# Pacing of the row gathers that the GpSimd queue issues for each edge group

A Trainium2 kernel in raw Bass, reviewed for correctness before it was run.

## The reference

~~~python
import numpy as np
import jax
import jax.numpy as jnp
def _softmax(x, axis=-1):
    return jax.nn.softmax(x, axis=axis)
def _gelu(x):
    return jax.nn.gelu(x, approximate=True)
def _silu(x):
    return jax.nn.silu(x)
def _sigmoid(x):
    return jax.nn.sigmoid(x)
def _layernorm(x, axis=-1, eps=1e-05):
    m = jnp.mean(x, axis=axis, keepdims=True)
    v = jnp.var(x, axis=axis, keepdims=True)
    return (x - m) / jnp.sqrt(v + eps)
def _scatter_add(tgt, idx, src, axis=0):
    return tgt.at[idx].add(src)
def _segment_sum(src, seg, n):
    return jax.ops.segment_sum(src, seg, n)
kernel_name = 'mk_gps_d1_gnn_r32_48c606'
def setup_inputs(seed: int=0):
    np.random.seed(seed)
    _w = jnp.asarray
    def _rec_inputs():
        import jax
        import jax.numpy as jnp
        _gk = jax.random.key(seed)
        x = -0.0003713 + 1 * jax.random.normal(jax.random.fold_in(_gk, 1), (3125, 256), jnp.float32)
        src = jax.random.randint(jax.random.fold_in(_gk, 2), (50000,), 0, 3125, jnp.int32)
        dst = jax.random.randint(jax.random.fold_in(_gk, 3), (50000,), 0, 3125, jnp.int32)
        _o = jnp.argsort(dst, stable=True)
        src = src[_o]
        dst = dst[_o]
        return (x, src, dst)
    x, src, dst = _rec_inputs()
    def _L0_gnn_setup():
        import jax, jax.numpy as jnp
        import numpy as np
        N = 50000
        E = 25000
        F_IN = 256
        K = 8
        F_OUT = 32
        NEG_SLOPE = 0.2
        key = jax.random.key(seed)
        k1, k2, k3, k4, k5, k6 = jax.random.split(key, 6)
        x = jax.random.normal(k1, (N, F_IN), dtype=jnp.float32)
        edge_index = jax.random.randint(k2, (2, E), 0, N, dtype=jnp.int64)
        W = jax.random.normal(k3, (F_IN, K * F_OUT), dtype=jnp.float32) * (2.0 / (F_IN + K * F_OUT)) ** 0.5
        b = jax.random.uniform(k4, (K * F_OUT,), dtype=jnp.float32)
        a_src = jax.random.normal(k5, (1, K, F_OUT), dtype=jnp.float32) * (2.0 / (K * F_OUT + 1)) ** 0.5
        a_trg = jax.random.normal(k6, (1, K, F_OUT), dtype=jnp.float32) * (2.0 / (K * F_OUT + 1)) ** 0.5
        return {'x': x, 'edge_index': edge_index, 'W': W, 'b': b, 'a_src': a_src, 'a_trg': a_trg}
    _L0_gnn_all = _L0_gnn_setup()
    _L0_gnn_in = {k: v for k, v in _L0_gnn_all.items() if k in ('W', 'b', 'a_src', 'a_trg')}
    del _L0_gnn_all
    def _L0_mix_setup():
        import jax, jax.numpy as jnp
        import numpy as np
        C_CURV = 1.0
        MIN_NORM = 1e-15
        BALL_EPS = 1e-05
        ATT_EPS = 1e-15
        DIM = 32
        def _norm(x):
            return jnp.clip(jnp.linalg.norm(x, axis=-1, keepdims=True), MIN_NORM)
        def proj(x, c):
            maxnorm = (1.0 - BALL_EPS) / jnp.sqrt(c)
            n = _norm(x)
            return jnp.where(n > maxnorm, x / n * maxnorm, x)
        def expmap0(u, c):
            sc = jnp.sqrt(c)
            n = _norm(u)
            return jnp.tanh(sc * n) * u / (sc * n)
        def logmap0(p, c):
            sc = jnp.sqrt(c)
            n = _norm(p)
            return jnp.arctanh(jnp.clip(sc * n, -1.0 + 1e-07, 1.0 - 1e-07)) * p / (sc * n)
        def mobius_add(x, y, c):
            x2 = jnp.sum(x * x, -1, keepdims=True)
            y2 = jnp.sum(y * y, -1, keepdims=True)
            xy = jnp.sum(x * y, -1, keepdims=True)
            num = (1 + 2 * c * xy + c * y2) * x + (1 - c * x2) * y
            den = 1 + 2 * c * xy + c * c * x2 * y2
            return num / jnp.clip(den, MIN_NORM)
        def conv1d(x, w, pad, groups=1):
            return jax.lax.conv_general_dilated(x, w, (1,), [(pad, pad)], dimension_numbers=('NCH', 'OIH', 'NCH'), feature_group_count=groups)
        def batchnorm(x, gamma, beta):
            mean = jnp.mean(x, axis=(0, 2), keepdims=True)
            var = jnp.var(x, axis=(0, 2), keepdims=True)
            xn = (x - mean) * jax.lax.rsqrt(var + 1e-05)
            return gamma[None, :, None] * xn + beta[None, :, None]
        def _reference_tuple_inner(x, w_qkv, bn_gamma, bn_beta, w_dw, w_pw, w_res, b_res):
            c = C_CURV
            h = logmap0(proj(x, c), c)
            h = jnp.transpose(h, (1, 2, 0))
            h = conv1d(h, w_qkv, pad=2)
            h = batchnorm(h, bn_gamma, bn_beta)
            h = jax.nn.relu(jnp.transpose(h, (2, 0, 1)))
            qkv = proj(expmap0(h, c), c)
            t = jnp.transpose(logmap0(proj(qkv, c), c), (1, 2, 0))
            s = conv1d(t, w_dw, pad=2, groups=t.shape[1])
            s = conv1d(s, w_pw, pad=0, groups=t.shape[1] // DIM)
            cat = jnp.concatenate([t, s], axis=1)
            ai = proj(expmap0(jnp.transpose(cat, (2, 0, 1)), c), c)
            t2 = logmap0(proj(ai, c), c)
            L, N, C2 = t2.shape
            g = C2 // (3 * DIM)
            qkv3 = jnp.transpose(t2, (1, 2, 0)).reshape(N, g, 3 * DIM, L)
            q, k, v = jnp.split(qkv3, 3, axis=2)
            q = jax.nn.relu(q)
            k = jax.nn.relu(k)
            vk = jnp.einsum('ngdl,ngel->ngde', v, k)
            out = jnp.einsum('ngde,ngdl->ngdl', vk, q)
            out = out / (jnp.sum(v, -1, keepdims=True) + ATT_EPS)
            out = jnp.transpose(out.reshape(N, g * DIM, L), (2, 0, 1))
            fx_h = proj(expmap0(out, c), c)
            ft = jnp.transpose(logmap0(proj(fx_h, c), c), (1, 2, 0))
            ft = conv1d(ft, w_res, pad=0) + b_res[None, :, None]
            fx = proj(expmap0(jnp.transpose(ft, (2, 0, 1)), c), c)
            residual = mobius_add(fx, x, c)
            return (fx, residual)
        key = jax.random.key(seed)
        ks = jax.random.split(key, 6)
        L, N, C, TD = (64, 16, 256, 256)
        x = jax.random.normal(ks[0], (L, N, C), jnp.float32) * 0.05
        w_qkv = jax.random.normal(ks[1], (3 * TD, C, 5), jnp.float32) / np.sqrt(C * 5)
        bn_gamma = jnp.ones((3 * TD,), jnp.float32)
        bn_beta = jnp.zeros((3 * TD,), jnp.float32)
        w_dw = jax.random.normal(ks[2], (3 * TD, 1, 5), jnp.float32) / np.sqrt(5.0)
        w_pw = jax.random.normal(ks[3], (3 * TD, DIM, 1), jnp.float32) / np.sqrt(DIM)
        w_res = jax.random.normal(ks[4], (C, 2 * TD, 1), jnp.float32) / np.sqrt(2 * TD)
        b_res = jnp.zeros((C,), jnp.float32)
        return {'x': x, 'w_qkv': w_qkv, 'bn_gamma': bn_gamma, 'bn_beta': bn_beta, 'w_dw': w_dw, 'w_pw': w_pw, 'w_res': w_res, 'b_res': b_res}
    _L0_mix_all = _L0_mix_setup()
    _L0_mix_in = {k: v for k, v in _L0_mix_all.items() if k in ('w_qkv', 'bn_gamma', 'bn_beta', 'w_dw', 'w_pw', 'w_res', 'b_res')}
    del _L0_mix_all
    def _L0_ffn_setup():
        import jax, jax.numpy as jnp
        import numpy as np
        BN_EPS = 0.001
        def _bn(h, g, b, m, v):
            return g * (h - m) * jax.lax.rsqrt(v + BN_EPS) + b
        key = jax.random.key(seed)
        ks = jax.random.split(key, 8)
        B, F, Df = (256, 64, 256)
        E, H, D = (8, 256, 256)
        s1 = 1.0 / np.sqrt(Df)
        s2 = 1.0 / np.sqrt(H)
        return {'x': jax.random.normal(ks[0], (B, F, Df), jnp.float32), 'Wr': jax.random.normal(ks[1], (Df, E), jnp.float32) * s1, 'br': jnp.zeros((E,), jnp.float32), 'W1': jax.random.normal(ks[2], (E, Df, H), jnp.float32) * s1, 'b1': jnp.zeros((E, H), jnp.float32), 'g1': jnp.ones((E, H), jnp.float32), 'be1': jnp.zeros((E, H), jnp.float32), 'm1': jnp.zeros((E, H), jnp.float32), 'v1': jnp.ones((E, H), jnp.float32), 'W2': jax.random.normal(ks[3], (E, H, H), jnp.float32) * s2, 'b2': jnp.zeros((E, H), jnp.float32), 'g2': jnp.ones((E, H), jnp.float32), 'be2': jnp.zeros((E, H), jnp.float32), 'm2': jnp.zeros((E, H), jnp.float32), 'v2': jnp.ones((E, H), jnp.float32), 'Wo': jax.random.normal(ks[4], (E, H, D), jnp.float32) * s2, 'bo': jnp.zeros((E, D), jnp.float32)}
    _L0_ffn_all = _L0_ffn_setup()
    _L0_ffn_in = {k: v for k, v in _L0_ffn_all.items() if k in ('Wr', 'br', 'W1', 'b1', 'g1', 'be1', 'm1', 'v1', 'W2', 'b2', 'g2', 'be2', 'm2', 'v2', 'Wo', 'bo')}
    del _L0_ffn_all
    return {'x': x, 'src': src, 'dst': dst, 'L0_gnn_W': _L0_gnn_in['W'], 'L0_gnn_b': _L0_gnn_in['b'], 'L0_gnn_a_src': _L0_gnn_in['a_src'], 'L0_gnn_a_trg': _L0_gnn_in['a_trg'], 'L0_mix_w_qkv': _L0_mix_in['w_qkv'], 'L0_mix_bn_gamma': _L0_mix_in['bn_gamma'], 'L0_mix_bn_beta': _L0_mix_in['bn_beta'], 'L0_mix_w_dw': _L0_mix_in['w_dw'], 'L0_mix_w_pw': _L0_mix_in['w_pw'], 'L0_mix_w_res': _L0_mix_in['w_res'], 'L0_mix_b_res': _L0_mix_in['b_res'], 'L0_ffn_Wr': _L0_ffn_in['Wr'], 'L0_ffn_br': _L0_ffn_in['br'], 'L0_ffn_W1': _L0_ffn_in['W1'], 'L0_ffn_b1': _L0_ffn_in['b1'], 'L0_ffn_g1': _L0_ffn_in['g1'], 'L0_ffn_be1': _L0_ffn_in['be1'], 'L0_ffn_m1': _L0_ffn_in['m1'], 'L0_ffn_v1': _L0_ffn_in['v1'], 'L0_ffn_W2': _L0_ffn_in['W2'], 'L0_ffn_b2': _L0_ffn_in['b2'], 'L0_ffn_g2': _L0_ffn_in['g2'], 'L0_ffn_be2': _L0_ffn_in['be2'], 'L0_ffn_m2': _L0_ffn_in['m2'], 'L0_ffn_v2': _L0_ffn_in['v2'], 'L0_ffn_Wo': _L0_ffn_in['Wo'], 'L0_ffn_bo': _L0_ffn_in['bo']}
def reference(x, src, dst, L0_gnn_W, L0_gnn_b, L0_gnn_a_src, L0_gnn_a_trg, L0_mix_w_qkv, L0_mix_bn_gamma, L0_mix_bn_beta, L0_mix_w_dw, L0_mix_w_pw, L0_mix_w_res, L0_mix_b_res, L0_ffn_Wr, L0_ffn_br, L0_ffn_W1, L0_ffn_b1, L0_ffn_g1, L0_ffn_be1, L0_ffn_m1, L0_ffn_v1, L0_ffn_W2, L0_ffn_b2, L0_ffn_g2, L0_ffn_be2, L0_ffn_m2, L0_ffn_v2, L0_ffn_Wo, L0_ffn_bo):
    import jax
    import jax.numpy as jnp
    def _L0_gnn_ref(x, edge_index, W, b, a_src, a_trg):
        import jax, jax.numpy as jnp
        import numpy as np
        N = 50000
        E = 25000
        F_IN = 256
        K = 8
        F_OUT = 32
        NEG_SLOPE = 0.2
        n = x.shape[0]
        loops = jnp.arange(n, dtype=edge_index.dtype)
        src = jnp.concatenate([edge_index[0], loops])
        trg = jnp.concatenate([edge_index[1], loops])
        h_prime = (x @ W + b).reshape(n, K, F_OUT)
        h_src = jnp.sum(h_prime * a_src, axis=2)
        h_trg = jnp.sum(h_prime * a_trg, axis=2)
        e = h_src[src] + h_trg[trg]
        e = jax.nn.leaky_relu(e, negative_slope=NEG_SLOPE)
        e = e - jnp.max(e)
        exp_e = jnp.exp(e)
        denom = jax.ops.segment_sum(exp_e, trg, num_segments=n)
        alpha = exp_e / (denom[trg] + 1e-10)
        msg = h_prime[src] * alpha[:, :, None]
        out = jax.ops.segment_sum(msg, trg, num_segments=n)
        return out.reshape(n, K * F_OUT)
    def _L0_mix_ref(x, w_qkv, bn_gamma, bn_beta, w_dw, w_pw, w_res, b_res):
        import jax, jax.numpy as jnp
        import numpy as np
        C_CURV = 1.0
        MIN_NORM = 1e-15
        BALL_EPS = 1e-05
        ATT_EPS = 1e-15
        DIM = 32
        def _norm(x):
            return jnp.clip(jnp.linalg.norm(x, axis=-1, keepdims=True), MIN_NORM)
        def proj(x, c):
            maxnorm = (1.0 - BALL_EPS) / jnp.sqrt(c)
            n = _norm(x)
            return jnp.where(n > maxnorm, x / n * maxnorm, x)
        def expmap0(u, c):
            sc = jnp.sqrt(c)
            n = _norm(u)
            return jnp.tanh(sc * n) * u / (sc * n)
        def logmap0(p, c):
            sc = jnp.sqrt(c)
            n = _norm(p)
            return jnp.arctanh(jnp.clip(sc * n, -1.0 + 1e-07, 1.0 - 1e-07)) * p / (sc * n)
        def mobius_add(x, y, c):
            x2 = jnp.sum(x * x, -1, keepdims=True)
            y2 = jnp.sum(y * y, -1, keepdims=True)
            xy = jnp.sum(x * y, -1, keepdims=True)
            num = (1 + 2 * c * xy + c * y2) * x + (1 - c * x2) * y
            den = 1 + 2 * c * xy + c * c * x2 * y2
            return num / jnp.clip(den, MIN_NORM)
        def conv1d(x, w, pad, groups=1):
            return jax.lax.conv_general_dilated(x, w, (1,), [(pad, pad)], dimension_numbers=('NCH', 'OIH', 'NCH'), feature_group_count=groups)
        def batchnorm(x, gamma, beta):
            mean = jnp.mean(x, axis=(0, 2), keepdims=True)
            var = jnp.var(x, axis=(0, 2), keepdims=True)
            xn = (x - mean) * jax.lax.rsqrt(var + 1e-05)
            return gamma[None, :, None] * xn + beta[None, :, None]
        def _reference_tuple_inner(x, w_qkv, bn_gamma, bn_beta, w_dw, w_pw, w_res, b_res):
            c = C_CURV
            h = logmap0(proj(x, c), c)
            h = jnp.transpose(h, (1, 2, 0))
            h = conv1d(h, w_qkv, pad=2)
            h = batchnorm(h, bn_gamma, bn_beta)
            h = jax.nn.relu(jnp.transpose(h, (2, 0, 1)))
            qkv = proj(expmap0(h, c), c)
            t = jnp.transpose(logmap0(proj(qkv, c), c), (1, 2, 0))
            s = conv1d(t, w_dw, pad=2, groups=t.shape[1])
            s = conv1d(s, w_pw, pad=0, groups=t.shape[1] // DIM)
            cat = jnp.concatenate([t, s], axis=1)
            ai = proj(expmap0(jnp.transpose(cat, (2, 0, 1)), c), c)
            t2 = logmap0(proj(ai, c), c)
            L, N, C2 = t2.shape
            g = C2 // (3 * DIM)
            qkv3 = jnp.transpose(t2, (1, 2, 0)).reshape(N, g, 3 * DIM, L)
            q, k, v = jnp.split(qkv3, 3, axis=2)
            q = jax.nn.relu(q)
            k = jax.nn.relu(k)
            vk = jnp.einsum('ngdl,ngel->ngde', v, k)
            out = jnp.einsum('ngde,ngdl->ngdl', vk, q)
            out = out / (jnp.sum(v, -1, keepdims=True) + ATT_EPS)
            out = jnp.transpose(out.reshape(N, g * DIM, L), (2, 0, 1))
            fx_h = proj(expmap0(out, c), c)
            ft = jnp.transpose(logmap0(proj(fx_h, c), c), (1, 2, 0))
            ft = conv1d(ft, w_res, pad=0) + b_res[None, :, None]
            fx = proj(expmap0(jnp.transpose(ft, (2, 0, 1)), c), c)
            residual = mobius_add(fx, x, c)
            return (fx, residual)
        return _reference_tuple_inner(x, w_qkv, bn_gamma, bn_beta, w_dw, w_pw, w_res, b_res)[0]
    def _L0_ffn_ref(x, Wr, br, W1, b1, g1, be1, m1, v1, W2, b2, g2, be2, m2, v2, Wo, bo):
        import jax, jax.numpy as jnp
        import numpy as np
        BN_EPS = 0.001
        def _bn(h, g, b, m, v):
            return g * (h - m) * jax.lax.rsqrt(v + BN_EPS) + b
        feat = jnp.mean(x, axis=0)
        w = jax.nn.softmax(feat @ Wr + br, axis=-1)
        h = jnp.einsum('bfd,edh->bfeh', x, W1) + b1
        h = jax.nn.relu(_bn(h, g1, be1, m1, v1))
        h = jnp.einsum('bfeh,ehk->bfek', h, W2) + b2
        h = jax.nn.relu(_bn(h, g2, be2, m2, v2))
        y = jnp.einsum('bfeh,ehd->bfed', h, Wo) + bo
        return jnp.einsum('bfed,fe->bfd', y, w)
    edge_index = jnp.stack([src, dst])
    xn = _layernorm(x, axis=-1)
    x = x + _L0_gnn_ref(xn, edge_index, L0_gnn_W, L0_gnn_b, L0_gnn_a_src, L0_gnn_a_trg) + _L0_mix_ref(xn[None], L0_mix_w_qkv, L0_mix_bn_gamma, L0_mix_bn_beta, L0_mix_w_dw, L0_mix_w_pw, L0_mix_w_res, L0_mix_b_res)[0]
    x = x + _L0_ffn_ref(_layernorm(x, axis=-1)[None], L0_ffn_Wr, L0_ffn_br, L0_ffn_W1, L0_ffn_b1, L0_ffn_g1, L0_ffn_be1, L0_ffn_m1, L0_ffn_v1, L0_ffn_W2, L0_ffn_b2, L0_ffn_g2, L0_ffn_be2, L0_ffn_m2, L0_ffn_v2, L0_ffn_Wo, L0_ffn_bo)[0]
    return x
_drawn_inputs = setup_inputs
def setup_inputs(seed=0):
    import zlib
    import numpy as np
    out = dict(_drawn_inputs(seed))
    spreads = {'L0_mix_bn_gamma': (1.0, 0.6),
     'L0_mix_bn_beta': (0.0, 0.562),
     'L0_mix_b_res': (0.0, 0.43),
     'L0_ffn_br': (0.0, 0.1),
     'L0_ffn_b1': (0.0, 0.381),
     'L0_ffn_g1': (1.0, 0.2),
     'L0_ffn_be1': (0.0, 0.376),
     'L0_ffn_m1': (0.0, 0.364),
     'L0_ffn_v1': (1.0, 0.6),
     'L0_ffn_b2': (0.0, 0.27),
     'L0_ffn_g2': (1.0, 0.2),
     'L0_ffn_be2': (0.0, 0.28),
     'L0_ffn_m2': (0.0, 0.28),
     'L0_ffn_v2': (1.0, 0.6),
     'L0_ffn_bo': (0.0, 0.1)}
    factors = {'L0_mix_w_dw': 8.0, 'L0_mix_w_pw': 8.0}
    for name, (base, spread) in spreads.items():
        noise = np.random.default_rng([zlib.crc32(name.encode()), seed]).standard_normal(out[name].shape)
        drawn = base * np.exp(spread * noise) if base else spread * noise
        out[name] = jnp.asarray(drawn.astype(out[name].dtype))
    for name, factor in factors.items():
        out[name] = (out[name] * factor).astype(out[name].dtype)
    return out
~~~

## The kernel before

This version passed the check below.

Parts that the change does not touch are left out, as marked.

~~~python
import math
from contextlib import ExitStack
import numpy as np
import concourse.bass as bass
from concourse import mybir
F32 = mybir.dt.float32
F32R = mybir.dt.float32r
BF16 = mybir.dt.bfloat16
I32 = mybir.dt.int32
I16 = mybir.dt.int16
ALU = mybir.AluOpType
ACT = mybir.ActivationFunctionType
AX = mybir.AxisListType
P = 128
N = 3125
E = 50000
F = 256
KC = F // P
H = 8
DH = F // H
NT = -(-N // P)
LASTN = N - (NT - 1) * P
NPAD = NT * P
HW = F + 2 * H
ROW = F + H
XP = F + 2
C2 = 768
MC = C2 // P
OC = 512
NX = 8
LN_EPS, BN_EPS, FBN_EPS, ATT_EPS, GAT_EPS = 1e-5, 1e-5, 1e-3, 1e-15, 1e-10
MIN_NORM = 1e-15
MAXNORM = float(np.float32(1.0 - 1e-5))
ATANH_MAX = math.atanh(MAXNORM)
SLOPE = 0.2
EC = 12
EG = EC * P
NG = -(-E // EG)
LASTE = E - (NG - 1) * EG
REST, PART = divmod(LASTE, P)
CHUNKS = [EC] * (NG - 1) + [-(-LASTE // P)]
TSHIFT = P.bit_length() - 1
PAD_DST = -1000000
SLOTS = 5
ROUNDS = 3 * -(-NT // 2)
EXPS = ROW
ROWC = 384
XT = 8
MIX0 = 2
LEAD = 2
PARTS = 3
XS = 12
BLOCKS = 7
BLOCK_TILES = [NT // BLOCKS + (i < NT % BLOCKS) for i in range(BLOCKS)]
FIRST_TILE = [sum(BLOCK_TILES[:b]) for b in range(BLOCKS)]
STEPS = [(e, i) for i in range(BLOCKS) for e in range(2)] + [(e, i) for e in range(2, NX) for i in range(BLOCKS)]
RAMP = 2 * BLOCKS
FIRST_STEP = {e: STEPS.index((e, 0)) for e in range(NX)}
LAST_STEP = {e: STEPS.index((e, BLOCKS - 1)) for e in range(NX)}
SPLIT = {FIRST_STEP[e] - 2 + m: (e, m) for e in range(2, NX) for m in range(3)}
HALVES = [[(t, min(2, FIRST_TILE[b] + BLOCK_TILES[b] - t)) for t in range(FIRST_TILE[b], FIRST_TILE[b] + BLOCK_TILES[b], 2)]
          for b in range(BLOCKS)]
NA = 16
PAIRS = [(t, min(2, NT - t)) for t in range(0, NT, 2)]
MAXB = 512
# ... lines 66 to 80 left out
def program(nc, a, out):
    with ExitStack() as ctx:
        def sb(name, shape, dt=F32):
            return ctx.enter_context(nc.sbuf_tensor(name, shape, dt))
        def sem(name):
            return ctx.enter_context(nc.semaphore(name))
        table = nc.dram_tensor("projected_rows", [NPAD, ROW], F32, kind="Internal").ap()
        ranges = nc.dram_tensor("group_ranges", [2 * NG], I32, kind="Internal").ap()
        firsts = nc.dram_tensor("group_firsts", [2 * NG], I32, kind="Internal").ap()
        dst16 = nc.dram_tensor("targets16", [NG * EG], I16, kind="Internal").ap()
        bank = [ctx.enter_context(nc.psum_tensor(f"bank{i}", [P, 512], F32)) for i in range(8)]
        b_q, b_k, b_v, b_o, b_z, b_hte = bank[:6]
        b_seg = bank[6:8]
        with ExitStack() as late:
            def late_sb(name, columns_, dt=F32R):
                return late.enter_context(nc.sbuf_tensor(name, [P, columns_], dt))
# ... lines 97 to 100 left out
            ew_all = late_sb("ew", 2 * 2 * 3 * KC * F)
            late_sb("under_slots", (SLOTS + 1) * EC * ROW - 2 * KC * NPAD - 2 * 2 * 3 * KC * F, F32)
            hid_all = [late_sb(f"hid{i}", KC * MAXB, F32) for i in range(2)]
            hil_all = [late_sb(f"hil{i}", KC * MAXB) for i in range(8)]
        FRH, FRL = (b[:, :].rearrange("p (k n) -> p k n", k=KC) for b in (frh_all, frl_all))
# ... lines 106 to 110 left out
        with ExitStack() as early_stack:
            def early_sb(name, columns_, dt=F32):
                return early_stack.enter_context(nc.sbuf_tensor(name, [P, columns_], dt))
# ... lines 114 to 118 left out
        FM = sb("feat_rows", [P, KC, NPAD])
        mixed = FM[:, :, :].rearrange("p c (t n) -> p t c n", n=P)
        ACC = sb("sums", [P, NT + 1, ROW])
        G = [sb(f"G{i}", [P, EC, ROW]) for i in range(SLOTS)]
# ... lines 123 to 126 left out
        U = sb("U", [P, 2, 3, OC])
# ... lines 128 to 131 left out
        TT = [b[:, 0:2 * MC * P].rearrange("p (c n) -> p c n", c=MC) for b in (tt_all, tt_odd)]
# ... lines 133 to 177 left out
        ablk = sb("ablk", [P, KC, 2 * H])
        sq3 = [sb(f"sq3{i}", [P, 3]) for i in range(2)]
        tiny = sb("tiny", [P, 24])
        epsr = [sb(f"epsr{i}", [P, 2]) for i in range(2)]
        lneps = sb("lneps", [P, 1])
        ksum = sb("ksum", [P, 16])
        wr = sb("wr", [P, KC, NX])
        wrh = sb("wrh", [P, KC, NX], F32R)
        wrl = sb("wrl", [P, KC, NX], F32R)
        brb = sb("brb", [P, NX])
        gred = sb("gred", [P, 4])
        fvec = sb("fvec", [P, 10, KC * NX])
        ftmp = sb("ftmp", [P, 2, KC * NX])
        faff = sb("faff", [P, 4, KC * NX])
        gate = sb("gate", [P, NT, NX])
        winv = sb("winv", [P, NT, H])
        uflat = U[:, :, :, :].rearrange("p a m n -> p (a m n)")
        early = uflat.bitcast(I32)
        dst_rows = early[0:NG, 0:EG]
        dst_l = early[:, EG:EG + NG * EC].rearrange("p (g c) -> p g c", c=EC)
        mod_l = early[:, EG + NG * EC:EG + 2 * NG * EC].rearrange("p (g c) -> p g c", c=EC)
        row_i = early[:, 2432:2432 + P]
        first_i = early[:, 2560:2560 + NG]
        firstm_i = early[:, 2560 + NG:2560 + 2 * NG]
        prod = uflat[:, 0:KC * C2].rearrange("p (k n) -> p k n", k=KC)
        xst = uflat[:, 0:XS * F].rearrange("p (t f) -> p t f", f=F)
        d16 = ohT[1][:, :].bitcast(I16)[0:NG, 0:EG]
        ohf = [oh[i][:, :, :].rearrange("p c w -> p (c w)") for i in range(2)]
        wx = ohf[0][:, 0:KC * HW].rearrange("p (k n) -> p k n", k=KC)
        hbias = ohf[0][:, KC * HW:(KC + 1) * HW]
        wT = ohf[1][:, 0:KC * F].rearrange("p (c n) -> p c n", c=KC)
        bcolb = ohf[1][:, KC * F:KC * F + 256].rearrange("p (c m) -> p c m", c=KC)
        row_f = ohf[1][:, 1024:1024 + P]
        wpw = oT[:, 0:MC * 32].rearrange("p (c o) -> p c o", c=MC)
        S = ohf[1][:, 0:2 * XP].rearrange("p (k n) -> p k n", k=KC)
        kbuf = [U[:, i, 0, :] for i in range(2)]
        vbuf = [U[:, i, 1, :] for i in range(2)]
        qbuf = [U[:, i, 2, :] for i in range(2)]
        nspill = exr[:, :, :].rearrange("p t h -> p (t h)").bitcast(BF16)
        spill = [junk[:, :].bitcast(BF16)[:, i * 512:(i + 1) * 512] for i in range(2)]
        bo4 = wres[:, :, :].rearrange("p c f -> p (c f)")
        gT = ip[:, 1:3, :].rearrange("p c n -> p (c n)")
        names = ("rstd f0 inv_f0 n2 n t0 t1 t2 fsq no2 rs nf2 ff scale nb").split()
        nd = {k: nodes[:, i, :] for i, k in enumerate(names)}
        s = {}
        for names_ in (
            "x_pad x_last w_in w_mix w_ffn edge_fill edges idn consts",
            "vchain achain gchain rsq_in rsq_out",
            "wa_ready wa_mm wx_ready rng_ready rng_out rng_in d16_ready d16_out",
            "xs_ready tr_done fs_ready proj_mm hp_ready tout",
            "cm_in cm_tr cm_red cm_mm exs_in exs_out k_mm shifted cov_mm s_copied",
            "sw_mm prod_ready var_mm baff_ready acc_init",
            "z_mm z_evac u_mm u_evac fsq_ready qk_ready eps_ready",
            "o_ready o_tr oT_ready r_mm mixed_ready no2_ready",
            "dstb_free win_tmp win_ready hte_ready z_part z_done zl_ready exp_done msg_ready",
            "seg_ready acc_done g_free xoT xhte xoh xseg",
            "ft_ready nf2_ready th_in th_out m_ready faff_in faff_out wr_hi wr_lo",
            "mx_tr mx_red mx_mm winv_ready weighed rstd_in rstd_out xs2_in xs2_ready tr2_done",
            "frh_ready frl_ready lg_mm sm_in sm_out gates gt_tr gt_ready bo_clear bo_in bo_mm x2b",
            "w_hi w_lo h1_mm h1_r h1_hi h1_lo h2_mm h2_r h2_hi h2_lo y_mm y_add out_done",
        ):
            s.update({k: sem(k) for k in names_.split()})
        x_part = [sem(f"x_part{i}") for i in range((NT - 1) // XT)]
        gath = [sem(f"gath{i}") for i in range(SLOTS)]
        dstl = [sem(f"dstl{i}") for i in range(2)]
        x_back = [sem(f"x_back{i}") for i in range(XS)]
        w_raw = [sem(f"w_raw{i}") for i in range(2)]
        def exps(par, chunks=EC):
            return b_seg[par][:, EXPS:EXPS + chunks * H].rearrange("p (c h) -> p c h", c=chunks)
        def rounds_of(t):
            if t == -1:
                return (0,), (1, 2)
            first_ = 3 * (t // 2 + 1)
            both = ((first_,), (first_ + 1,)) if t % 2 == 0 else ((first_ + 2,), ())
            return tuple(tuple(r for r in slot if r < ROUNDS) for slot in both)
        def round_of(r):
            pair, part = divmod(r, 3)
            start = 2 * pair * P
            return pair, range(2 * part, 2 * part + 2), start, min(2 * P, NPAD - start)
        def tiles_of(b):
            return range(FIRST_TILE[b], FIRST_TILE[b] + BLOCK_TILES[b])
        def outputs_of(b):
            for j in range(-(-columns(b) // P)):
                size = min(P, columns(b) - j * P)
                yield j, slice(j * P, j * P + size), bank[4 + j // 2][0:size, (j % 2) * F:(j % 2 + 1) * F]
        block = ctx.enter_context(nc.Block())
        @block.sync
        def _(sp):
            sp.wait_ge(s["x_pad"], 1)
            full = (NT - 1) * P
            for part, t in zip(x_part, range(0, NT - 1, XT)):
                sp.dma_start(x_in[:, t:t + XT, 0:F], a["x"][t * P:(t + XT) * P, :].rearrange("(t p) f -> p t f", p=P)).then_inc(part, 16)
            sp.dma_start(x_in[0:LASTN, NT - 1, 0:F], a["x"][full:N, :]).then_inc(s["x_last"], 16)
            for dst, src in (
                (wx[:, :, 0:F], a["W"].rearrange("(k p) n -> p k n", p=P)),
                (wT, a["WT"].rearrange("(c p) i -> p c i", p=P)),
                (acol[:, :], a["acol"]), (bcol[:, :], a["bcol"]),
                (hbias[:, 0:F], a["b"][None, :].broadcast_to([P, F])),
            ):
                sp.dma_start(dst, src).then_inc(s["w_in"], 16)
            sp.wait_ge(s["edge_fill"], 2)
            whole = (NG - 1) * EG
            sp.dma_start(dst_rows[0:NG - 1, :], a["dst"][0:whole].rearrange("(g e) -> g e", e=EG)).then_inc(s["edges"], 16)
            sp.dma_start(dst_rows[NG - 1:NG, 0:LASTE], a["dst"][whole:E][None, :]).then_inc(s["edges"], 16)
            sp.dma_start(dst_rows[NG - 1:NG, LASTE:EG], a["dst"][whole:whole + EG - LASTE][None, :]).then_inc(s["edges"], 16)
            for buf, lay, flat in ((src_l, "src_l", "src"), (dst_l, "dst_l", "dst")):
                sp.dma_start(buf[:, 0:NG - 1, :], a[lay]).then_inc(s["edges"], 16)
                sp.dma_start(buf[:, NG - 1, 0:REST], a[flat + "_t"]).then_inc(s["edges"], 16)
                sp.dma_start(buf[0:PART, NG - 1, REST:REST + 1], a[flat][whole + REST * P:E][:, None]).then_inc(s["edges"], 16)
            for dst, src in (
                (wqkv, a["wqkv"].rearrange("(k p) n -> p k n", p=P)),
                (wpw, a["wpw"]), (mixvec[:, :, :], a["mixvec"]),
                (wres[:, :, :], a["wres"].rearrange("(c p) n -> p c n", p=P)),
                (bres[:, :], a["b_res"][None, :].broadcast_to([P, F])),
            ):
                sp.dma_start(dst, src).then_inc(s["w_mix"], 16)
            for dst, src in ((fvec[:, :, :], a["fvec"]), (wr[:, :, :], a["Wr"].rearrange("(k p) e -> p k e", p=P)),
                             (brb[:, :], a["br"][None, :].broadcast_to([P, NX]))):
                sp.dma_start(dst, src).then_inc(s["w_ffn"], 16)
            sp.wait_ge(s["rng_ready"], 1)
            sp.dma_start(ranges.rearrange("(g c) -> g c", c=2), rng_i[:, 0:2]).then_inc(s["rng_out"], 16)
            for c in range(2):
                sp.dma_start(firsts[c * NG:(c + 1) * NG][:, None], rng_i[:, 2 + c:3 + c]).then_inc(s["rng_out"], 16)
            sp.wait_ge(s["d16_ready"], 1)
            sp.dma_start(dst16.rearrange("(g e) -> g e", e=EG), d16).then_inc(s["d16_out"], 16)
            sp.wait_ge(s["rng_out"], 48)
            sp.dma_start(tab[:, :, :], ranges.rearrange("(a g c) -> a g c", a=1, c=2)).then_inc(s["rng_in"], 16)
            sp.dma_start(first_i, firsts[None, 0:NG].broadcast_to([P, NG])).then_inc(s["rng_in"], 16)
            sp.dma_start(firstm_i, firsts[None, NG:2 * NG].broadcast_to([P, NG])).then_inc(s["rng_in"], 16)
            def targets(g):
                edges = CHUNKS[g] * P
                need(sp, s["dstb_free"], g - 1)
                sp.dma_start(dstb[g % 2][:, 0:edges], dst16[g * EG:g * EG + edges][None, :].broadcast_to([P, edges])).then_inc(dstl[g % 2], 16)
            sp.wait_ge(s["d16_out"], 16)
            targets(0)
            targets(1)
            for t in range(NT):
                sp.wait_ge(s["hp_ready"], t + 1)
                sp.dma_start(table[t * P:(t + 1) * P, :], ACC[:, t, :]).then_inc(s["tout"], 16)
            def weights(e):
                for m, w in enumerate(("W1", "W2", "Wo")):
                    src = a[w][e:e + 1].rearrange("e (k p) f -> p (e k) f", p=P)
                    sp.dma_start(raw[e % 2][:, m], src).then_inc(w_raw[e % 2], 16)
            for g in range(2, NG):
                if g == NT + MIX0 + 4:
                    sp.wait_ge(s["o_tr"], NT)
                    sp.wait_ge(s["no2_ready"], NT)
                    for t in range(XS):
                        sp.dma_start(xst[:, t, :], a["x"][t * P:(t + 1) * P, :]).then_inc(x_back[t], 16)
                targets(g)
                if g == NT + MIX0 + 4:
                    sp.wait_ge(s["u_mm"], 3 * NT)
                    sp.wait_ge(s["z_mm"], ROUNDS)
                    weights(0)
                    weights(1)
            for t in range(XS, NT):
                sp.wait_ge(s["m_ready"], t - XS + 1)
                rows = min(P, N - t * P)
                sp.dma_start(xst[0:rows, t % XS, :], a["x"][t * P:t * P + rows, :]).then_inc(x_back[t % XS], 16)
            sp.wait_ge(s["bo_clear"], 1)
            for q in range(4):
                for j in range(4):
                    row = (q * 4 + j) * NX
                    sp.dma_start(bo4[row:row + NX, j * F:(j + 1) * F], a["bo"]).then_inc(s["bo_in"], 16)
            for e in range(2, NX):
                sp.wait_ge(s["w_hi"], 3 * (e - 1))
                sp.wait_ge(s["w_lo"], 3 * (e - 1))
                weights(e)
            full = (NX - 1) * BLOCKS
            for b in range(BLOCKS):
                sp.wait_ge(s["y_add"], full + b + 1)
                for t in tiles_of(b):
                    rows = min(P, N - t * P)
                    sp.dma_start(out[t * P:t * P + rows, :].rearrange("n (c f) -> n c f", c=KC), mixed[0:rows, t]).then_inc(s["out_done"], 16)
            sp.wait_ge(s["out_done"], 16 * NT)
        @block.gpsimd
        def _(pool):
            g = nc.gpsimd
            chain = Chain(pool, s["gchain"])
            g.memset(x_in[:, NT - 1, 0:F], 0.0).then_inc(s["x_pad"], 1)
            g.memset(src_l[:, NG - 1, :], 0).then_inc(s["edge_fill"], 1)
            g.memset(dst_l[:, NG - 1, :], PAD_DST).then_inc(s["edge_fill"], 1)
            g.memset(ones[:, :], 1.0).then_inc(s["consts"], 1)
            g.memset(ablk[:, :, :], 0.0).then_inc(s["consts"], 1)
            g.memset(ip[:, 1:MC + 1, :], 0.0).then_inc(s["consts"], 1)
            chain.link(g.memset(ident[:, :], 0.0))
            g.iota(row_i, pattern=[[1, P]], base=0, channel_multiplier=0).then_inc(s["consts"], 1)
            g.iota(col_i[:, :], pattern=[[0, 1]], base=0, channel_multiplier=1).then_inc(s["consts"], 1)
            g.affine_select(out=ident[:, :], in_=ident[:, :], compare_op=ALU.not_equal, fill=1.0, base=0,
                            pattern=[[-1, P]], channel_multiplier=1).then_inc(s["idn"], 1)
            g.memset(avg[:, :], 1.0 / P).then_inc(s["consts"], 1)
            g.memset(x_in[:, :, F:XP], 1.0).then_inc(s["consts"], 1)
            def gather(grp):
                slot, t = grp % SLOTS, grp - LEAD - MIX0
                need(pool, s["g_free"], grp - SLOTS + 1)
                if grp == 1:
                    pool.wait_ge(s["sw_mm"], 1)
                if grp == 2:
                    pool.wait_ge(s["var_mm"], 1)
                need(pool, s["hte_ready"], grp)
                for c in range(CHUNKS[grp]):
                    if c == 9 and 0 <= t < NT:
                        pool.wait_ge(s["u_mm"], 3 * t + 3)
                    g.indirect_dma_start(
                        out=G[slot][:, c, :], out_offset=None, in_=table[:, :],
                        in_offset=bass.IndirectOffsetOnAxis(ap=src_l[:, grp, c:c + 1], axis=0),
                    ).then_inc(gath[slot], 16)
            pool.wait_ge(s["edges"], 16 * 9)
            pool.wait_ge(s["tout"], 16 * NT)
            for grp in range(NG):
                gather(grp)
            pool.wait_ge(s["r_mm"], NT)
            g.memset(bo4, 0.0).then_inc(s["bo_clear"], 1)
        @block.scalar
        def _(act):
            A = nc.scalar
            chain = Chain(act, s["achain"])
            act.wait_ge(s["rsq_in"], 1)
            A.activation(nd["t0"], nd["t1"], ACT.Sqrt).then_inc(s["rsq_out"], 1)
            act.wait_ge(s["rsq_in"], 2)
            A.activation(nd["n"], nd["n2"], ACT.Sqrt).then_inc(s["rsq_out"], 1)
            act.wait_ge(s["rsq_in"], 3)
            A.activation(nd["t1"], nd["t0"], ACT.Ln).then_inc(s["rsq_out"], 1)
            act.preload_act_table_set("natural_log_exp_and_others")
            act.wait_ge(s["wa_mm"], 1)
            A.copy(wx[:, :, F:HW], b_z[:, 0:KC * 2 * H].rearrange("p (k h) -> p k h", k=KC)).then_inc(s["wx_ready"], 1)
            A.copy(hbias[:, F:HW], b_z[:, 64:64 + 2 * H]).then_inc(s["wx_ready"], 1)
            for t in range(NT):
                act.wait_ge(s["tr_done"], t + 1)
                A.copy(FM[:, :, t * P:(t + 1) * P], bank[t % 2][:, 0:F].rearrange("p (k n) -> p k n", k=KC)).then_inc(s["fs_ready"], 1)
            act.wait_ge(s["exs_in"], 1)
            A.activation(b_z[:, 0:NT * H].rearrange("p (t h) -> p t h", h=H), exr[:, :, :], ACT.Exp, bias=negc[:, 0:1]).then_inc(s["exs_out"], 1)
            act.wait_ge(s["cov_mm"], 1)
            for m in range(KC):
                A.copy(S[:, m, 0:F + 1], bank[m][:, 0:F + 1]).then_inc(s["s_copied"], 1)
            def exponentials(g):
                ch, par = CHUNKS[g], g % 2
                act.wait_ge(s["zl_ready"], g + 1)
                A.activation(G[g % SLOTS][:, 0:ch, F:ROW], zed[par][:, 0:ch, :], ACT.Exp, bias=negc[:, 0:1])
                if g >= 2:
                    act.wait_ge(s["acc_done"], g - 1)
                    act.wait_ge(s["g_free"], g - 1)
                A.activation(exps(par, ch), zed[par][:, 0:ch, :], ACT.Exp, bias=negc[:, 0:1]).then_inc(s["exp_done"], 1)
            def out_features(t):
                act.wait_ge(s["o_tr"], t + 1)
                A.copy(oT[:, :], b_o[:, :]).then_inc(s["oT_ready"], 1)
                A.activation(vbuf[t % 2], qbuf[t % 2], ACT.Square, accum_out=nd["no2"][:, t:t + 1]).then_inc(s["no2_ready"], 1)
            def squares(t):
                for m in range(3):
                    act.wait_ge(s["u_mm"], 3 * t + m + 1)
                    if m == 1:
                        A.activation(kbuf[t % 2], b_k[:, :], ACT.Relu)
                    need(act, s["u_evac"], 3 * t + m - 1)
                    A.activation(spill[(3 * t + m) % 2], bank[m][:, :], ACT.Square, accum_out=sq3[t % 2][:, m:m + 1]).then_inc(s["u_evac"], 1)
            def epsilon(t):
                e = epsr[t % 2]
                act.wait_ge(s["fsq_ready"], t + 1)
                need(act, s["no2_ready"], t - 1)
                chain.link(A.activation(e[:, 0:1], nd["fsq"][:, t:t + 1], ACT.Ln))
                chain.link(A.activation(e[:, 1:2], e[:, 0:1], ACT.Exp, scale=0.5, bias=lneps[:, 0:1]))
                A.activation(vbuf[t % 2], b_v[:, :], ACT.Identity, bias=e[:, 1:2]).then_inc(s["eps_ready"], 1)
            def batch_norm(r):
                pair, chunks, _, cols = round_of(r)
                act.wait_ge(s["z_mm"], r + 1)
                for i, c in enumerate(chunks):
                    ins = A.activation(TT[pair % 2][:, c, 0:cols], b_z[:, i * 256:i * 256 + cols], ACT.Relu,
                                       bias=baff[:, 1, c:c + 1], scale=baff[:, 0, c:c + 1])
                ins.then_inc(s["z_evac"], 1)
            def mixed_out(t):
                act.wait_ge(s["r_mm"], t + 1)
                A.copy(mixed[:, t], b_o[:, 0:F].rearrange("p (c n) -> p c n", c=KC)).then_inc(s["mixed_ready"], 1)
            def norms(t):
                act.wait_ge(s["ft_ready"], t + 1)
                need(act, s["nf2_ready"], t)
                A.activation(nspill[:, 0:F].rearrange("p (c n) -> p c n", c=KC), mixed[:, t], ACT.Square,
                             accum_out=nd["nf2"][:, t:t + 1]).then_inc(s["nf2_ready"], 1)
            def split_weights(e, m):
                ends = ("h1_mm", KC), ("h2_mm", KC), ("y_mm", 1)
                act.wait_ge(w_raw[e % 2], 48 * (e // 2 + 1))
                if e < 2:
                    act.wait_ge(s["g_free"], NG - 3)
                else:
                    act.wait_ge(s[ends[m][0]], ends[m][1] * (LAST_STEP[e - 2] + 1))
                A.copy(ew[:, e % 2, 0, m], raw[e % 2][:, m]).then_inc(s["w_hi"], 1)
            def scale_in(tiles):
                chain.link(A.activation(nd["t1"][:, tiles], nd["t0"][:, tiles], ACT.Ln))
                A.activation(nd["rs"][:, tiles], nd["t1"][:, tiles], ACT.Exp, scale=-0.5).then_inc(s["rsq_out"], 1)
            exponentials(0)
            act.wait_ge(s["rsq_in"], 4)
            chain.link(A.activation(tiny[:, 12:18], tiny[:, 6:12], ACT.Ln))
            A.activation(tiny[:, 18:24], tiny[:, 12:18], ACT.Exp, scale=-0.5).then_inc(s["rsq_out"], 1)
            act.wait_ge(s["baff_ready"], 1)
            for g in range(NG):
                t = g - MIX0
                if 0 <= t - 1 < NT:
                    out_features(t - 1)
                if g + 1 < NG:
                    exponentials(g + 1)
                if 0 <= t < NT:
                    squares(t)
                    epsilon(t)
                early_rounds, late_rounds = rounds_of(t) if -1 <= t < NT else ((), ())
                for r in early_rounds:
                    batch_norm(r)
                if 0 <= t - 1 < NT:
                    mixed_out(t - 1)
                for r in late_rounds:
                    batch_norm(r)
                if g == NA + MIX0 + 1:
                    act.wait_ge(s["rsq_in"], 5)
                    scale_in(slice(0, NA))
                if NA + MIX0 + 2 <= g < NA + MIX0 + 2 + NA // 2:
                    for i in range(2):
                        norms(2 * (g - NA - MIX0 - 2) + i)
                if g == NT + MIX0:
                    act.wait_ge(s["rsq_in"], 6)
                    scale_in(slice(NA, NT))
                if g == NT + MIX0 + 1:
                    act.wait_ge(s["faff_in"], 1)
                    chain.link(A.activation(ftmp[:, :, :], fvec[:, 4:10:5, :], ACT.Ln))
                    A.activation(faff[:, 0:4:2, :], ftmp[:, :, :], ACT.Exp, scale=-0.5).then_inc(s["faff_out"], 1)
                    A.copy(wrh[:, :, :], wr[:, :, :]).then_inc(s["wr_hi"], 1)
                    for tt in range(NA, NT):
                        norms(tt)
                    act.wait_ge(s["th_in"], 1)
                    chain.link(A.activation(nd["t1"], nd["t0"], ACT.Ln))
                    A.activation(nd["ff"], nd["t1"], ACT.Exp, scale=-0.5).then_inc(s["rsq_out"], 1)
                if g == NT + MIX0 + 2:
                    act.wait_ge(s["th_in"], 2)
                    A.activation(nd["t1"], nd["n"], ACT.Tanh).then_inc(s["th_out"], 1)
                    act.preload_act_table_set("natural_log_exp_and_others")
                if g == NG - 2:
                    for e in range(2):
                        for m in range(3):
                            split_weights(e, m)
            def rstd(b):
                act.wait_ge(s["rstd_in"], b + 1)
                cols = slice(FIRST_TILE[b], FIRST_TILE[b] + BLOCK_TILES[b])
                chain.link(A.activation(nd["t2"][:, cols], nd["t1"][:, cols], ACT.Ln))
                A.activation(nd["rstd"][:, cols], nd["t2"][:, cols], ACT.Exp, scale=-0.5).then_inc(s["rstd_out"], 1)
            def norm2(b):
                act.wait_ge(s["xs2_in"], b + 1)
                for t in tiles_of(b):
                    A.activation(ACC[:, t, 0:F].rearrange("p (c n) -> p c n", c=KC), mixed[:, t], ACT.Identity,
                                 bias=nd["nb"][:, t:t + 1], scale=nd["rstd"][:, t:t + 1]).then_inc(s["xs2_ready"], 1)
            def features2(t, n, half):
                act.wait_ge(s["tr2_done"], t + n)
                A.copy(FRH[:, :, t * P:(t + n) * P].rearrange("p k (t n) -> p k t n", n=P),
                       bank[6 + half][:, 0:n * F].rearrange("p (t k n) -> p k t n", k=KC, n=P)).then_inc(s["frh_ready"], n)
            def softmax(b):
                act.wait_ge(s["sm_in"], b + 1)
                tiles = slice(FIRST_TILE[b], FIRST_TILE[b] + BLOCK_TILES[b])
                A.activation(gate[:, tiles, :], gate[:, tiles, :], ACT.Exp).then_inc(s["sm_out"], 1)
            def hidden(n, layer):
                (e, b), par = STEPS[n], n % 2
                cols = columns(b)
                mm, done, hi, lo = (s[f"h{layer + 1}_{x}"] for x in ("mm", "r", "hi", "lo"))
                for m in range(KC):
                    act.wait_ge(mm, n * KC + m + 1)
                    if m == 0:
                        need(act, lo, n)
                    j = e * KC + m
                    A.activation(hid[layer][:, m, 0:cols], bank[2 * layer + m][:, 0:cols], ACT.Relu, bias=faff[:, 2 * layer + 1, j:j + 1],
                                 scale=faff[:, 2 * layer, j:j + 1]).then_inc(done, 1)
                if layer == 0:
                    need(act, s["h2_mm"], (n - 1) * KC)
                else:
                    need(act, s["y_mm"], n - 1)
                act.wait_ge(done, n * KC + KC)
                A.copy(hidh[layer][par][:, :, 0:cols], hid[layer][:, :, 0:cols]).then_inc(hi, 1)
            def features_of(b):
                for half, (t, n) in enumerate(HALVES[b]):
                    features2(t, n, half)
            rstd(0)
            norm2(0)
            features_of(0)
            rstd(1)
            hidden(0, 0)
            norm2(1)
            softmax(0)
            total = NX * BLOCKS
            for n in range(total):
                b, odd = divmod(n, 2)
                if n + 1 < total:
                    hidden(n + 1, 0)
                if n in SPLIT:
                    split_weights(*SPLIT[n])
                if odd and b + 2 < BLOCKS:
                    rstd(b + 2)
                if odd and b + 1 < BLOCKS:
                    softmax(b + 1)
                hidden(n, 1)
                if not odd and b + 1 < BLOCKS:
                    features_of(b + 1)
                if odd and b + 2 < BLOCKS:
                    norm2(b + 2)
                if n == RAMP:
                    act.wait_ge(s["gt_tr"], 1)
                    A.copy(gT[:, 0:P], bank[6][:, 0:P])
                    A.copy(gT[0:NT * NX - P, P:2 * P], bank[6][0:NT * NX - P, P:2 * P]).then_inc(s["gt_ready"], 1)
        @block.tensor
        def _(pe):
            T = nc.tensor
            pe.wait_ge(s["wa_ready"], 2)
# ... lines 582 to 644 left out
            def per_edge(g):
                par, w = g % 2, PARTS * H
                for c in range(CHUNKS[g]):
                    ins = T.matmul(b_hte[:, c * w:(c + 1) * w], ohT[par][:, c * P:(c + 1) * P], hsel[par][:, :], start=True, stop=True)
                return ins
# ... lines 650 to 653 left out
            def sums_of(g):
                ch = CHUNKS[g]
                for c in range(ch):
                    ins = T.matmul(b_seg[g % 2][:, 0:ROW], oh[g % 2][:, c, :], G[g % SLOTS][:, c, :], start=(c == 0), stop=(c == ch - 1))
                return ins
            later = {}
# ... lines 660 to 849 left out
        def _(dve):
            V = nc.vector
# ... lines 852 to 992 left out
            def window(g):
# ... lines 994 to 998 left out
                dve.wait_ge(dstl[par], 16 * (g // 2 + 1))
                edges = CHUNKS[g] * P
                V.tensor_scalar(ohT[par][:, 0:edges], dstb[par][:, 0:edges], target[:, g:g + 1], None, ALU.is_equal)
                dve.wait_ge(s["win_tmp"], g + 1)
# ... lines 1003 to 1006 left out
            def scores(g):
                ch, par = CHUNKS[g], g % 2
                z = zed[par][:, 0:ch, :]
                dve.wait_ge(gath[g % SLOTS], sum(16 * CHUNKS[i] for i in range(g % SLOTS, g + 1, SLOTS)))
                dve.wait_ge(s["hte_ready"], g + 1)
                V.tensor_reduce(z, parts_of(ch), AX.X, ALU.add).then_inc(s["z_part"], 1)
                dve.wait_ge(s["z_part"], g + 1)
                V.tensor_tensor(z, z, G[g % SLOTS][:, 0:ch, F:ROW], ALU.add).then_inc(s["z_done"], 1)
                more = more_of[g]
                with dve.If(more > 0):
# ... lines 1017 to 1043 left out
            def messages(g):
                ch, par = CHUNKS[g], g % 2
                dve.wait_ge(s["exp_done"], g + 1)
                onehot(oh[par][:, 0:ch, :], key[:, g, 0:ch], par, ch)
                parts = [(P, slice(0, EC))] if ch == EC else [(P, slice(0, REST)), (PART, slice(REST, REST + 1))]
                for rows, cs in parts:
                    V.tensor_tensor(mxe[0:rows, cs, :], mxe[0:rows, cs, :], exps(par)[0:rows, cs, :], ALU.max)
                m3 = G[g % SLOTS][:, 0:ch, 0:F].rearrange("p c (h d) -> p c h d", h=H)
                V.tensor_tensor(m3, m3, exps(par, ch)[:, :, :, None].broadcast_to([P, ch, H, DH]), ALU.mult).then_inc(s["msg_ready"], 1)
            def accumulate(g, tile):
# ... lines 1054 to 1061 left out
            def collect(g):
                ch, par = CHUNKS[g], g % 2
                tile, more = tile_of.pop(g), more_of.pop(g)
                need(dve, s["acc_done"], g)
# ... lines 1066 to 1379 left out
def kernel(**inputs):
# ... lines 1381 to 1384 left out
    args = {k: nc.dram_tensor(f"in_{k}", v.shape, mybir.dt.from_np(v.dtype), kind="ExternalInput").ap() for k, v in arrays.items()}
    out = nc.dram_tensor("out", (N, F), F32, kind="ExternalOutput").ap()
# ... lines 1387 to 1390 left out
~~~

## The change

Each edge group fetches its projected rows from the DRAM table with up to twelve indirect DMAs into one of five slots. The change limits how many of these are outstanding: from the third chunk on, the queue waits on the slot's own completion semaphore before it issues the next gather, so about two are in flight at a time. The wait value is built from the chunks that earlier groups already landed in that slot (`landed`) plus the chunks of the present group. The data path, the slots and the consumer's wait stay as they were.

~~~diff
--- before.py
+++ after.py
@@ -374,11 +374,14 @@
                     pool.wait_ge(s["sw_mm"], 1)
                 if grp == 2:
                     pool.wait_ge(s["var_mm"], 1)
                 need(pool, s["hte_ready"], grp)
+                landed = sum(CHUNKS[i] for i in range(slot, grp, SLOTS))
                 for c in range(CHUNKS[grp]):
                     if c == 9 and 0 <= t < NT:
                         pool.wait_ge(s["u_mm"], 3 * t + 3)
+                    if c >= 2:
+                        pool.wait_ge(gath[slot], 16 * (landed + c - 1))
                     g.indirect_dma_start(
                         out=G[slot][:, c, :], out_offset=None, in_=table[:, :],
                         in_offset=bass.IndirectOffsetOnAxis(ap=src_l[:, grp, c:c + 1], axis=0),
                     ).then_inc(gath[slot], 16)
~~~

## The check

The check is the build for the chip, then a run in the instruction-level simulator with its race detector on. The run must end, and the outputs must be finite and agree with the reference within bounds. The ways it can end:

A. it passes
B. a data race: two accesses to the same memory (SBUF, PSUM or DRAM) that nothing orders, a PSUM bank conflict among them
C. a semaphore race: a wait that different increments can meet, or an increment or clear that is not ordered with a wait and can change what the wait sees
D. deadlock or hang: instructions wait on each other for ever, whether the build finds the cycle, the simulator stops, or the run times out
E. NaN or inf turns up in an output or on the way
F. wrong values: finite, but they differ from the reference by more than the check allows
G. a read of memory that was never written or still holds another tile's data, or an access out of bounds
H. the build refuses the kernel: no space, an operand or instruction that the hardware rules do not allow, or a check of the builder such as low-precision accumulation
I. the chip stops the program with an error

## The review, before the run

The change only adds waits on the GpSimd stream. It moves no buffer, shape, dtype or arithmetic.

**Counts.** NG = ceil(50000/1536) = 33. Groups 0 to 31 have 12 chunks. The last has 848 edges, so 7 chunks.
- For `grp`, `landed` sums the groups `slot, slot+5, ...` below it. Group 5 gives 12, group 32 (slot 2) gives 6·12 = 72.
- Before chunk c the queue has issued `landed + c` gathers on `gath[slot]`, each worth 16. The wait asks for `16 * (landed + c - 1)`, one DMA fewer than issued, so it can always be reached.
- The consumer's wait, `sum(16 * CHUNKS[i] for i in range(g % SLOTS, g + 1, SLOTS))`, is still the total after the whole group.

**Deadlock.** The added wait depends only on DMAs already issued by the same queue. The `u_mm` wait at c == 9, `hte_ready` and `g_free` keep their places and values. No new cross-engine edge is created, so no cycle appears.

**Slot reuse.** `need(pool, s["g_free"], grp - SLOTS + 1)` still precedes the first write to `G[slot]`. DVE had waited for the full count of the slot's previous group before that group was consumed. So the `16 * landed` base is settled when a new group starts.

**Data.** Each gather writes its own `G[slot][:, c, :]`. Readers take the full count. `table` is complete through `tout` at 16·NT, and `src_l` through `edges` at 16·9. Nothing reads a chunk on the strength of the new wait, so wrong values, NaN and unwritten reads have no route in.

**Semaphore meaning: the place that deserves the least trust.** The new line is `pool.wait_ge(gath[slot], 16 * (landed + c - 1))`. Take group 0, c = 2. Gathers 0 and 1 are both issued, with nothing between them, and both increment `gath[0]`. The wait asks for 16.
- Gather 0's 16 can meet it, gather 1's 16 can meet it, and so can a mix of partial engine completions from both.
- At c = 3 the wait asks for 32 with three gathers issued. Even if gather 0 is taken as landed, gathers 1 and 2 compete for the rest. The pattern repeats through c = 11 in every full group.
- The threshold therefore does not identify the oldest gather.

The Trainium skill's page "DMA: Bandwidth & Descriptors" says that DMAs on one queue do not complete in order. It also says that two in-flight DMAs sharing a semaphore can satisfy a count before the earlier one has landed, and it advises one semaphore per in-flight slot.

The rest of the kernel keeps that discipline. `x_part` has one semaphore per load, `x_back` one per staging slot, and `dstl` and `w_raw` one per parity. `edges`, `rng_out`, `tout` and `out_done` are waited on only at the total issued. Before the change `gath` obeyed it too: its one wait was for everything outstanding on the slot. The added wait is the only one visible that sits below the issued total while DMAs on that semaphore are in flight.

As a throttle, a loose wait would be harmless to values. But the race detector judges whether a wait has one set of increments that can meet it, and here it has several. The remaining route to a pass is a detector that treats the increments of one GpSimd DMA queue as ordered. The separate semaphores for back-to-back loads on the sync queue argue against that.

**Build.** One more semaphore wait per gather uses an existing call with an integer constant. No space or operand rule is touched.

Chances: A 0.17, B 0.02, C 0.76, D 0.02, E 0.005, F 0.005, G 0.005, H 0.01, I 0.005.

Forecast: C.

## The result

The version failed with a semaphore race.

~~~text
SemaphoreRace: Pool (I-360) waits for semaphore $219 gath0 >= 16, which can be met by Pool (I-354) (incremented it to 16) and also by Pool (I-357) (incremented it to 32): on hardware the wait may pass after either.
~~~

## The repair

A later version passed the same check. Against the failing version:

~~~diff
--- before.py
+++ after.py
@@ -232,24 +232,26 @@
             "dstb_free win_tmp win_ready hte_ready z_part z_done zl_ready exp_done msg_ready",
             "seg_ready acc_done g_free xoT xhte xoh xseg",
             "ft_ready nf2_ready th_in th_out m_ready faff_in faff_out wr_hi wr_lo",
             "mx_tr mx_red mx_mm winv_ready weighed rstd_in rstd_out xs2_in xs2_ready tr2_done",
             "frh_ready frl_ready lg_mm sm_in sm_out gates gt_tr gt_ready bo_clear bo_in bo_mm x2b",
             "w_hi w_lo h1_mm h1_r h1_hi h1_lo h2_mm h2_r h2_hi h2_lo y_mm y_add out_done",
         ):
             s.update({k: sem(k) for k in names_.split()})
         x_part = [sem(f"x_part{i}") for i in range((NT - 1) // XT)]
-        gath = [sem(f"gath{i}") for i in range(SLOTS)]
+        gath = [[sem(f"gath{i}_{j}") for j in range(2)] for i in range(SLOTS)]
         dstl = [sem(f"dstl{i}") for i in range(2)]
         x_back = [sem(f"x_back{i}") for i in range(XS)]
         w_raw = [sem(f"w_raw{i}") for i in range(2)]
         def exps(par, chunks=EC):
             return b_seg[par][:, EXPS:EXPS + chunks * H].rearrange("p (c h) -> p c h", c=chunks)
+        def landed(grp, half):
+            return 16 * sum((CHUNKS[i] + 1 - half) // 2 for i in range(grp % SLOTS, grp + 1, SLOTS))
         def rounds_of(t):
             if t == -1:
                 return (0,), (1, 2)
             first_ = 3 * (t // 2 + 1)
             both = ((first_,), (first_ + 1,)) if t % 2 == 0 else ((first_ + 2,), ())
             return tuple(tuple(r for r in slot if r < ROUNDS) for slot in both)
         def round_of(r):
             pair, part = divmod(r, 3)
             start = 2 * pair * P
@@ -369,28 +371,28 @@
             g.memset(x_in[:, :, F:XP], 1.0).then_inc(s["consts"], 1)
             def gather(grp):
                 slot, t = grp % SLOTS, grp - LEAD - MIX0
                 need(pool, s["g_free"], grp - SLOTS + 1)
                 if grp == 1:
                     pool.wait_ge(s["sw_mm"], 1)
                 if grp == 2:
                     pool.wait_ge(s["var_mm"], 1)
                 need(pool, s["hte_ready"], grp)
-                landed = sum(CHUNKS[i] for i in range(slot, grp, SLOTS))
+                earlier = [landed(grp - SLOTS, half) for half in range(2)]
                 for c in range(CHUNKS[grp]):
                     if c == 9 and 0 <= t < NT:
                         pool.wait_ge(s["u_mm"], 3 * t + 3)
                     if c >= 2:
-                        pool.wait_ge(gath[slot], 16 * (landed + c - 1))
+                        pool.wait_ge(gath[slot][c % 2], earlier[c % 2] + 16 * (c // 2))
                     g.indirect_dma_start(
                         out=G[slot][:, c, :], out_offset=None, in_=table[:, :],
                         in_offset=bass.IndirectOffsetOnAxis(ap=src_l[:, grp, c:c + 1], axis=0),
-                    ).then_inc(gath[slot], 16)
+                    ).then_inc(gath[slot][c % 2], 16)
             pool.wait_ge(s["edges"], 16 * 9)
             pool.wait_ge(s["tout"], 16 * NT)
             for grp in range(NG):
                 gather(grp)
             pool.wait_ge(s["r_mm"], NT)
             g.memset(bo4, 0.0).then_inc(s["bo_clear"], 1)
         @block.scalar
         def _(act):
             A = nc.scalar
@@ -1004,19 +1006,20 @@
                 V.tensor_scalar(ohT[par][:, 0:edges], dstb[par][:, 0:edges], target[:, g:g + 1], None, ALU.is_equal)
                 dve.wait_ge(s["win_tmp"], g + 1)
                 V.scalar_tensor_tensor(out=hsel[par][:, :], in0=lower, scalar=above[:, g:g + 1], in1=htmp[:, :],
                                        op0=ALU.mult, op1=ALU.add).then_inc(s["win_ready"], 1)
             def parts_of(ch):
                 return b_hte[:, 0:ch * PARTS * H].rearrange("p (c j h) -> p c h j", c=ch, j=PARTS)
             def scores(g):
                 ch, par = CHUNKS[g], g % 2
                 z = zed[par][:, 0:ch, :]
-                dve.wait_ge(gath[g % SLOTS], sum(16 * CHUNKS[i] for i in range(g % SLOTS, g + 1, SLOTS)))
+                for half in range(2):
+                    dve.wait_ge(gath[g % SLOTS][half], landed(g, half))
                 dve.wait_ge(s["hte_ready"], g + 1)
                 V.tensor_reduce(z, parts_of(ch), AX.X, ALU.add).then_inc(s["z_part"], 1)
                 dve.wait_ge(s["z_part"], g + 1)
                 V.tensor_tensor(z, z, G[g % SLOTS][:, 0:ch, F:ROW], ALU.add).then_inc(s["z_done"], 1)
                 more = more_of[g]
                 with dve.If(more > 0):
                     V.memset(dcur[:, 0:1], 0.0)
                     with dve.Fori(1, more + 1) as w:
                         done = dve.snap(turns_a)
~~~

## Which parts matter

Each of these was run through the same check:

- only the part of the repair at lines 247 to 247 (from `def rounds_of(t):`) of the failing version: failed with a semaphore race, as before

## Why

**The fault.** The added line `pool.wait_ge(gath[slot], 16 * (landed + c - 1))` waits below the total already issued on its semaphore, while several gathers that increment that semaphore may still be in flight.

**How the message comes about.** Take the first group on slot 0.
- `landed` is 0, because `range(slot, grp, SLOTS)` is empty.
- Chunks 0 and 1 are issued with no wait between them. Each ends with `.then_inc(gath[slot], 16)`, so the two bring `gath0` to 16 and then to 32.
- At c = 2 the wait asks for 16 * (0 + 2 - 1) = 16.

No other Pool wait on `gath0` asks for 16, and the two increments named in the message, to 16 and to 32, are the first two on that semaphore. So I-360 is the wait before chunk 2 of group 0, and I-354 and I-357 are the gathers of chunks 0 and 1. No wait orders those two gathers' completions, and by the message either can supply the 16. The wait does not say that chunk 0 has landed.

The arithmetic repeats at every later chunk. Before chunk c, `landed + c` gathers have been issued on the slot and the wait asks for one fewer. Only the first case is in the message; the later ones follow from the code.

The version without the added wait passed the same check. There the waits shown on `gath` are the one in `scores`, which asks for everything issued on the slot. No proper subset of the gathers can meet that number.

**What the repair does.** It gives each slot two semaphores, one per chunk parity. The lines that work together are these:
- the nested list `gath = [[sem(f"gath{i}_{j}") for j in range(2)] for i in range(SLOTS)]`;
- the increment `.then_inc(gath[slot][c % 2], 16)`;
- the wait `pool.wait_ge(gath[slot][c % 2], earlier[c % 2] + 16 * (c // 2))`.

Before chunk c, exactly c // 2 chunks of the same parity have been issued in the group, the newest being c - 2. The wait therefore asks for the full total issued on that semaphore. Each earlier chunk of that parity was itself waited for, so within a group only one gather is in flight per semaphore, and the wait can be met only by gather c - 2. At most two gathers of a group are still outstanding, one per parity. This cures the ambiguity; it does not merely silence the check.

The base `earlier` uses `landed(grp - SLOTS, half)`. For the first five groups its range is empty and it gives 0. For a 12-chunk group the halves count 6 and 6, and for the 7-chunk last group 4 and 3. The consumer in `scores` now waits for both totals, which the split makes necessary.

**The part that was run alone.** The insertion before `def rounds_of(t):` is the helper `landed(grp, half)`. By itself it failed as before. It changes no semaphore and no wait, because nothing in the failing version calls it. The repair needs it only to compute wait values.

**Not settled.** The semaphore split, the new wait and the two consumer waits were not run separately. Asking on the single semaphore for all that was issued, `16 * (landed + c)`, should also be unambiguous, but from chunk 2 on would leave one gather of the group in flight at a time (not run).

## On a chip

On a chip the wait could pass before the older gather has fully landed, since the Trainium skill's page "DMA: Bandwidth & Descriptors" says that in-flight DMAs sharing a semaphore can fill a count early. In the code shown it would only blur the pacing: each gather writes its own `G[slot][:, c, :]`, and `scores` still waits for the full total, so no wrong value follows from the visible lines. No chip run is shown.

## The review in hindsight

The review named the cause and chose the right letter. The deciding step was to put real numbers into the first trip that waits: "Gathers 0 and 1 are both issued, with nothing between them, and both increment `gath[0]`. The wait asks for 16." The tool's message gives that same value, with the same two increments as rival sources.

It also separated two questions that are easily merged. The count can always be reached, and no data depends on it, which closed deadlock and wrong values. Whether one set of increments alone can meet the count was asked separately, and that was where the fault lay. Comparing the new wait with the kernel's other DMA waits, which ask for the issued total wherever they are printed, supported the choice. Its doubt, a detector that treats one queue's increments as ordered, was stated openly and the run closed it.

## What to carry to other kernels

When a change adds a wait to throttle DMAs, compare the awaited value with the total already issued on that semaphore. If the value is lower and more than one of those DMAs may be in flight, the count does not say which has landed, and the race detector can reject the wait even when no data hangs on it. Rotate as many semaphores as DMAs are meant to be in flight, wait on each for everything issued on it, and split the consumer's wait to match.
